# A change to a kernel

A Trainium2 kernel in raw Bass. Each change is traced through the code before it is run; then its result is given, and at the end why.

## The inputs

From the reference program:

~~~python
kernel_name = 'mk_vit_tower_postln_d1_tok_img1024_r4_8a078d'
~~~

The reference program's inputs, by name, type and shape:

~~~text
x: float32 [16, 3, 96, 96]
L0_tok_W: float32 [768, 256]
L0_attn_ln1_g: float32 [256]
L0_attn_ln1_b: float32 [256]
L0_attn_Wqkv: float32 [256, 768]
L0_attn_bqkv: float32 [768]
L0_attn_Wo: float32 [256, 256]
L0_attn_bo: float32 [256]
L0_attn_ln2_g: float32 [256]
L0_attn_ln2_b: float32 [256]
L0_attn_W1: float32 [256, 1024]
L0_attn_b1: float32 [1024]
L0_attn_W2: float32 [1024, 256]
L0_attn_b2: float32 [256]
L0_ffn_W1: float32 [8, 256, 1024]
L0_ffn_b1: float32 [8, 1024]
L0_ffn_W2: float32 [8, 1024, 256]
L0_ffn_b2: float32 [8, 256]
L0_ffn_Wr: float32 [256, 8]
L0_ffn_br: float32 [8]
~~~

## The kernel

This version passes the check below. Parts that the changes do not touch are left out, as marked.

~~~python
from contextlib import ExitStack
import numpy as np
import concourse.bass as bass
from concourse.bass import ds
from concourse import mybir
ALU = mybir.AluOpType
ACT = mybir.ActivationFunctionType
F32 = mybir.dt.float32
BF16 = mybir.dt.bfloat16
I32 = mybir.dt.int32
AX = mybir.AxisListType.X
P = 128
IMGS, SEQ, D, H, HD = 16, 36, 256, 16, 16
TOK = IMGS * SEQ
KT = D // P
TILES = [(t, min(P, TOK - t)) for t in range(0, TOK, P)]
NT = len(TILES)
PATCH_K = 3 * 16 * 16 // P
F = 1024
FT = F // P
E = 8
PAIRS = IMGS // 2
EARLY_IMGS = 2 * P // SEQ // 2 * 2
HG = 3
GROUPS = [(o, min(HG, H - o)) for o in range(0, H, HG)]
VW = HD + 1
HB = 3 * HG
OT_AT = 2 * HB * VW
HO = 2 * HB
CH = P
NCH = (TOK - E) // CH + E
EXP_W = KT * F + FT * D
ROW_W = D + 2
EPS = 1e-5
NEG = -1e30
def const_layout():
    at, out = 0, {}
    for name, w in (("ident", P), ("headmask", 4), ("cos", NT * HD), ("sin", NT * HD), ("before", P), ("ones", P),
                    ("vmask", H * VW), ("causal", 8 * SEQ), ("id64", 64), ("tokno", NT), ("thr", E * NT),
                    ("earlier", E * E), ("chunkno", (NCH + 1) * E), ("slotno", CH), ("eidx", E)):
        out[name] = (at, at + w)
        at += w
    return out, at
def shape_constants():
# ... lines 45 to 47 left out
    def put(name, a):
        lo, hi = lay[name]
        c[:, lo:hi] = np.broadcast_to(a, (P,) + a.shape[1:]).reshape(P, hi - lo)
# ... lines 51 to 64 left out
    put("causal", np.tile(ca, (1, 8)))
    put("id64", (q[:, None] == np.arange(64)[None, :]).astype(np.float32))
    put("tokno", p[:, None] + P * np.arange(NT)[None, :] + 1.0)
    put("thr", np.tile(CH * np.arange(NT), E)[None, :])
# ... lines 69 to 73 left out
def tower(nc, xT_d, tokw_d, wqkv_d, wo_d, w1_d, w2_d, we_d, wr_d, b1_d, rows_d, cols_d, eb_d, const_d, out_d):
    ctx = ExitStack()
    with ctx:
        def sb(name, shape, dt=F32):
            return ctx.enter_context(nc.sbuf_tensor(name, shape, dt))
        def sem(name):
            return ctx.enter_context(nc.semaphore(name))
        lay, cw = const_layout()
        const = sb("const", [P, cw])
        def cst(name):
            return const[:, lay[name][0]:lay[name][1]]
        ident = cst("ident")
        xs_dram = nc.dram_tensor("chunk_rows", [(NCH + 1) * CH, ROW_W], F32, kind="Internal").ap()
        eb_dram = nc.dram_tensor("expert_bias_parts", [3, E * D], BF16, kind="Internal").ap()
        v_dram = nc.dram_tensor("v_scratch", [TOK, D], F32, kind="Internal").ap()
        RES = 2
# ... lines 90 to 92 left out
        def carve(n):
            at[0] += n
            assert at[0] <= (E - RES) * EXP_W
            return early[:, at[0] - n:at[0]]
# ... lines 97 to 115 left out
        res = sb("res", [P, NT, D])
        mid = sb("mid", [P, NT, D])
        pay = sb("pay", [P, NT, ROW_W])
        x2 = carve(NT * D).rearrange("p (i c) -> p i c", i=NT)
# ... lines 120 to 122 left out
        mv = sb("mv", [P, NT, 2])
        nw = sb("nw", [P, 4, NT])
# ... lines 125 to 130 left out
        QTW = TOK + 32
# ... lines 132 to 148 left out
        EBP = E * D // P
# ... lines 150 to 170 left out
        score = [ctx.enter_context(nc.psum_tensor(f"bank{b}{b + 1}", [P, 1024], F32)) for b in (0, 2)]
        bank = [score[b // 2][:, (b % 2) * 512:(b % 2 + 1) * 512] for b in range(4)]
        bank45 = ctx.enter_context(nc.psum_tensor("bank45", [P, 1024], F32))
        bank += [bank45[:, 0:512], bank45[:, 512:1024]]
        bank67 = ctx.enter_context(nc.psum_tensor("bank67", [P, 1024], F32))
# ... lines 176 to 187 left out
        pl = sem("pl")
# ... lines 189 to 211 left out
        oT_mm = sem("oT_mm")
        oT_ready = sem("oT_ready")
        mid_ready = sem("mid_ready")
        wo_mm = sem("wo_mm")
        x2_ready = sem("x2_ready")
        hx_ready = sem("hx_ready")
        up_mm = sem("up_mm")
# ... lines 219 to 225 left out
        eb_rest = sem("eb_rest")
        ebp_out = sem("ebp_out")
        ebr_in = sem("ebr_in")
        zero_ready = sem("zero_ready")
        rows_cleared = sem("rows_cleared")
        bf_ready = sem("bf_ready")
        logit_mm = sem("logit_mm")
        shift_ready = sem("shift_ready")
        expl_ready = sem("expl_ready")
        onehot_ready = sem("onehot_ready")
        rank_mm = sem("rank_mm")
        stat_ready = sem("stat_ready")
        row_ready = sem("row_ready")
        pay_ready = sem("pay_ready")
        meta_ready = sem("meta_ready")
        xs_out = sem("xs_out")
        x0_in = sem("x0_in")
        xe_in = sem("xe_in")
        xeT_mm = sem("xeT_mm")
        xeT_ready = sem("xeT_ready")
        perm_ready = sem("perm_ready")
        b1s_ready = sem("b1s_ready")
        w1s_ready, eup_mm, gh_ready, eh_ready = ([sem(f"{name}{s}") for s in range(2)] for name in
                                                 ("w1s_ready", "eup_mm", "gh_ready", "eh_ready"))
        ey_mm = sem("ey_mm")
        xk_ready = sem("xk_ready")
        y_room = sem("y_room")
        eout_ready = sem("eout_ready")
        store_begun = sem("store_begun")
        eout_room = sem("eout_room")
        estep = [sem(f"estep{j}") for j in range(14)]
        block = ctx.enter_context(nc.Block())
        def inverse_root(eng, link, vh, y, a, b, var):
            link(eng.tensor_scalar(vh, var, EPS, -0.5, ALU.add, ALU.mult))
            link(eng.tensor_scalar(y.bitcast(I32), vh.bitcast(I32), -0.5, float(0x5F3759DF - 0x40400000),
                                   ALU.mult, ALU.add))
            for _ in range(3):
                if y.shape[1] == 1:
                    link(eng.scalar_tensor_tensor(out=b, in0=y, scalar=y, in1=vh, op0=ALU.mult, op1=ALU.mult))
                else:
                    link(eng.tensor_tensor(a, y, y, ALU.mult))
                    link(eng.tensor_tensor(b, a, vh, ALU.mult))
                link(eng.scalar_tensor_tensor(out=y, in0=b, scalar=1.5, in1=y, op0=ALU.add, op1=ALU.mult))
        def chunks_in_use(eng):
            eng.wait_ge(meta_ready, 2)
            return eng.value_load(metai[0:1, NCH + 1:NCH + 2], min_val=1, max_val=NCH)
        @block.sync
        def _(sp):
            for k in range(PATCH_K):
                sp.dma_start(xT[:, k, :], xT_d[:, k, :]).then_inc(xt_in[k], 16)
                sp.dma_start(tokw[:, k, :], tokw_d[:, k, :]).then_inc(xt_in[k], 16)
            sp.dma_start(const[:, :], const_d).then_inc(const_in, 16)
            sp.dma_start(cols[:, :], cols_d).then_inc(const_in, 16)
            sp.dma_start(rows[:, :], rows_d.broadcast_to((P, 5 * D + E))).then_inc(rows_in, 16)
            sp.dma_start(wqkv[:, :, :], wqkv_d).then_inc(wqkv_in, 16)
# ... lines 281 to 290 left out
            for i, (t0, n) in enumerate(TILES):
                sp.wait_ge(vt_ready, i + 1)
                sp.dma_start(v_dram[t0:t0 + n, :], vt[0:n, i, :]).then_inc(vt_out[i], 16)
                if i in (2, NT - 1):
                    part = 0 if i == 2 else 1
                    lo, hi = (0, EARLY_IMGS) if part == 0 else (EARLY_IMGS, IMGS)
                    for t in range(2) if part == 0 else range(2, NT):
                        sp.wait_ge(vt_out[t], 16)
                    for j in range(HG):
                        sp.dma_start(vrep[SEQ * j:SEQ * (j + 1), lo:hi, :],
                                     v_dram.rearrange("(i k) c -> k i c", k=SEQ)[:, lo:hi, :])\
                            .then_inc(vrep_in[part], 16)
            for e in range(RES):
                sp.dma_start(we[:, e * EXP_W:(e + 1) * EXP_W], we_d[e]).then_inc(we_in[e], 16)
            sp.wait_ge(eb_split, 3)
            sp.dma_start(eb_dram.rearrange("s (p c) -> p s c", p=P), ebp[:, :, :]).then_inc(ebp_out, 16)
            sp.wait_ge(av_mm, PAIRS)
            sp.wait_ge(ebp_out, 16)
            for e in range(RES, E - 1):
                sp.dma_start(we[:, e * EXP_W:(e + 1) * EXP_W], we_d[e]).then_inc(we_in[e], 16)
            sp.wait_ge(oT_ready, PAIRS)
            sp.dma_start(ebr, eb_dram).then_inc(ebr_in, 16)
            sp.wait_ge(up_mm, 2 * FT)
# ... lines 314 to 326 left out
        def _(pe):
            def transpose_tile(l, i):
                t0, n = TILES[i]
                b = bank[(1 if l == 2 else 5) + i % 2]
                pe.wait_ge(nrm_ready[l], i + 1)
                if i >= 2:
                    pe.wait_ge(nT_ready[l], i - 1)
                for k in range(KT):
                    last = pe.transpose(b[:, k * P:k * P + n], nrm[l][0:n, i, k * P:(k + 1) * P], ident[0:n, 0:n])
                last.then_inc(nT_mm[l], 1)
            def embed(i, k):
                t0, n = TILES[i]
                last = pe.matmul(bank[i][0:n, 0:D], xT[:, k, t0:t0 + n], tokw[:, k, :],
                                 start=(k == 0), stop=(k == PATCH_K - 1))
                if k == PATCH_K - 1:
                    last.then_inc(tok_mm, 1)
# ... lines 343 to 368 left out
            def project_v(i):
                t0, n = TILES[i]
                dst = bank[6 if i == NT - 1 else 2 * (i % 2) + 1]
                for k in range(KT):
                    last = pe.matmul(dst[0:n, 0:D], nT[:, k, t0:t0 + n], wqkv[:, k, 2 * D:3 * D],
                                     start=(k == 0), stop=(k == KT - 1))
                last.then_inc(v_mm, 1)
            def turn_qk(i):
                t0, n = TILES[i]
                pe.wait_ge(rope_ready, i + 1)
                if i == 0:
                    pe.wait_ge(res_ready, NT)
                else:
                    pe.wait_ge(qT_ready, i)
                    pe.wait_ge(km_ready, i)
                for j, dst in enumerate((bank[4][:, 0:P], bank[4][:, P:2 * P], bank[7][:, 0:P], bank[4][:, 2 * P:3 * P])):
                    last = pe.transpose(dst[:, 0:n], ropec[0:n, i % 2, j * P:(j + 1) * P], ident[0:n, 0:n])
                last.then_inc(qkT_mm, 1)
            transpose_tile(0, 1)
            for i in range(NT):
                project_qk(i)
                if i < NT - 1:
                    project_v(i)
                if i + 2 < NT:
                    transpose_tile(0, i + 2)
                if i >= 1:
                    turn_qk(i - 1)
            def scores(p):
                tiles = -(-min((2 * p + 1) * SEQ + 64, TOK) // P)
                pe.wait_ge(qT_ready, tiles)
                pe.wait_ge(km_ready, tiles)
                if p == 0:
                    pe.wait_ge(mask_ready, 2)
                    pe.wait_ge(qk_ready, NT)
                    pe.wait_ge(vt_ready, NT - 1)
                if p == PAIRS - 1:
                    pe.wait_ge(qpad_ready, 1)
                if p >= 2:
                    pe.wait_ge(dif_ready, p - 1)
                for half in range(2):
                    r = slice(64 * half, 64 * half + 64)
                    for im in range(2):
                        pe.matmul(bank[2 * (p % 2) + half][64 * im:64 * im + 64, 0:8 * SEQ], id64[r, :], caus[r, :],
                                  start=True, stop=False, skip_group_check=True)
                for t in range(KT):
                    for half in range(2):
                        r = slice(64 * half, 64 * half + 64)
                        for im in range(2):
                            q0 = (2 * p + im) * SEQ
                            last = pe.matmul(bank[2 * (p % 2) + half][64 * im:64 * im + 64,
                                                                      t * 4 * SEQ:(t + 1) * 4 * SEQ],
                                             qT[r, t, q0:q0 + 64], km[r, t, :, q0:q0 + SEQ],
                                             start=False, stop=True, skip_group_check=True)
                last.then_inc(score_mm, 1)
            def turn_probs(p):
                pe.wait_ge(prob_ready, p + 1)
                if p >= 1:
                    pe.wait_ge(pT_ready, p)
                else:
                    pe.wait_ge(nT_ready[0], NT)
                    pe.wait_ge(qT_ready, NT)
                    pe.wait_ge(km_ready, NT)
                for g, (o, nh) in enumerate(GROUPS):
                    last = pe.transpose(bank45[0:nh * SEQ, g * P:(g + 1) * P],
                                        prob[:, p % 2, o * SEQ:(o + nh) * SEQ], ident)
                last.then_inc(pT_mm, 1)
            def values(p):
                pe.wait_ge(pT_ready, p + 1)
                pe.wait_ge(vb_ready, p + 2)
                if p == 0:
                    pe.wait_ge(vt_ready, NT)
                if 1 <= p < PAIRS - 1:
                    pe.wait_ge(on_ready, p)
                    pe.wait_ge(oT_ready, p)
                for g, (o, nh) in enumerate(GROUPS):
                    dst = bank[(4 if p == PAIRS - 1 else 6) + g // 3][:, 0:2 * HB * VW].rearrange("p (i n) -> p i n", i=2)
                    last = pe.matmul(dst[:, :, (g % 3) * HG * VW:(g % 3 + 1) * HG * VW], pT[0:nh * SEQ, p % 2, g, :],
                                     vb[0:nh * SEQ, 2 * p:2 * p + 2, o:o + HG, :].rearrange("p i o c -> p i (o c)"),
                                     start=True, stop=True)
                last.then_inc(av_mm, 1)
            def turn_out(p):
                pe.wait_ge(on_ready, p + 1)
                if p == PAIRS - 1:
                    pe.wait_ge(oT_ready, p)
                for k in range(KT):
                    last = pe.transpose(bank[6 + k][:, OT_AT:OT_AT + P], on[:, p % 2, k * P:(k + 1) * P], ident)
                last.then_inc(oT_mm, 1)
            def out_proj(i):
                t0, n = TILES[i]
                if i == 0:
                    pe.wait_ge(mlp_in, 64)
                    pe.wait_ge(dif_ready, PAIRS)
                if i == 3:
                    pe.wait_ge(pT_ready, PAIRS)
                pe.wait_ge(oT_ready, -(-(t0 + n) // (2 * SEQ)))
                for k in range(KT):
                    last = pe.matmul(bank[i][0:n, 0:D], oT[:, k, t0:t0 + n], wo[:, k, :],
                                     start=(k == 0), stop=(k == KT - 1))
                last.then_inc(wo_mm, 1)
            project_v(NT - 1)
            scores(0)
            scores(1)
            turn_qk(NT - 1)
            scores(2)
            turn_probs(0)
            for p in range(2, PAIRS):
                if p >= 3:
                    scores(p)
                    turn_out(p - 3)
                turn_probs(p - 1)
                values(p - 2)
            out_proj(0)
            out_proj(1)
            turn_out(PAIRS - 3)
            turn_probs(PAIRS - 1)
            values(PAIRS - 2)
            values(PAIRS - 1)
            out_proj(2)
            turn_out(PAIRS - 2)
            turn_out(PAIRS - 1)
            out_proj(3)
            for i in range(3):
                transpose_tile(1, i)
            out_proj(4)
            HT = TOK // 2
            half_tiles = [-(-HT * (s + 1) // P) for s in range(2)]
            for s in range(2):
                pe.wait_ge(nT_ready[1], half_tiles[s])
                for j in range(FT):
                    q = s * FT + j
                    if q == 0:
                        pe.wait_ge(x2_ready, NT)
                    if q == FT - 3:
                        for i in range(half_tiles[0], NT):
                            transpose_tile(1, i)
                    if q >= 4:
                        pe.wait_ge(hid_ready, q - 3)
                    for k in range(KT):
                        last = pe.matmul(bank[q % 4][:, 0:HT], w1[:, k, j * P:(j + 1) * P],
                                         nT[:, k, s * HT:(s + 1) * HT], start=(k == 0), stop=(k == KT - 1))
                    last.then_inc(up_mm, 1)
            for i, (t0, n) in enumerate(TILES):
                pe.wait_ge(hid_ready, FT if t0 + n <= HT else 2 * FT)
                if i == 1:
                    pe.wait_ge(nT_ready[1], NT)
                for j in range(FT):
                    last = pe.matmul(bank[(4 + i) % 8][0:n, 0:D], hidT[:, j, t0:t0 + n], w2[:, j, :],
                                     start=(j == 0), stop=(j == FT - 1))
                last.then_inc(down_mm, 1)
            def logits(i):
                t0, n = TILES[i]
                if i == 0:
                    pe.wait_ge(rows_in, 16)
                pe.matmul(bank[3][0:n, i * E:(i + 1) * E], cst("ones")[0:1, 0:n], rows[0:1, 5 * D:],
                          start=True, stop=False)
                pe.wait_ge(nT_ready[2], i + 1)
                for k in range(KT):
                    last = pe.matmul(bank[3][0:n, i * E:(i + 1) * E], nT[:, k, t0:t0 + n], wr[:, k, :],
                                     start=False, stop=(k == KT - 1))
                return last
            transpose_tile(2, 0)
# ... lines 530 to 536 left out
            for i in range(NT + 1):
                for j in range(min(i + 1, NT)):
                    last = pe.matmul(bank[4][:, i * E:(i + 1) * E], beforeb[:, :] if j == i else onesb[:, :],
                                     onehotb[:, j, :], start=(j == 0), stop=(j == min(i, NT - 1)))
            last.then_inc(rank_mm, 1)
            def turn_rows(c):
                pe.wait_ge(xe_in, 16 * c)
                for k in range(KT):
                    last = pe.transpose(bank[5][:, k * P:(k + 1) * P], xe[:, k * P:(k + 1) * P], ident)
                last.then_inc(xeT_mm, 1)
            def expert_up(c, first=False):
                pe.wait_ge(xeT_ready, c + 1)
                for s in range(2):
                    pe.wait_ge(w1s_ready[s], c + 1)
                    if not first:
                        pe.wait_ge(gh_ready[s], c)
                    for j in range(4):
                        for k in range(KT):
                            at = (2 * s + k) * 512 + j * P
                            last = pe.matmul(bank[s][:, j * P:(j + 1) * P], w1s[:, at // D, at % D:at % D + P],
                                             xeT[:, k, :], start=(k == 0), stop=(k == KT - 1))
                    last.then_inc(eup_mm[s], 1)
            def expert_down(done, e, dst=bank[6], last_chunk=False):
                hidden, ready = (gh, gh_ready) if last_chunk else (eh, eh_ready)
                pe.wait_ge(ready[0], done)
                if not last_chunk:
                    pe.wait_ge(y_room, done)
                pe.matmul(dst[:, 0:D], onesb[0:3, :], ebr[:, ds(e * D, D)], start=True, stop=False)
                for j in range(FT):
                    if j == 4:
                        pe.wait_ge(ready[1], done)
                    last = pe.matmul(dst[:, 0:D], hidden[:, j, :], we[:, ds(e * EXP_W + KT * F + j * D, D)],
                                     start=False, stop=(j == FT - 1))
                last.then_inc(ey_mm, 1)
            pe.wait_ge(perm_ready, 1)
# ... lines 572 to 578 left out
            def expert_of(c):
                return pe.value_load(metai[0:1, ds(c, 1)], min_val=0, max_val=E - 1)
            pe.wait_ge(ebr_in, 16)
            for e in range(E):
                pe.wait_ge(we_in[e], 16)
            expert_up(0, first=True)
            turn_rows(1)
            expert_up(1)
            turn_rows(2)
            expert_down(1, expert_of(0))
            with pe.Fori(2, NCH) as c:
                with pe.If(c < n_chunks):
                    expert_up(c)
                    turn_rows(c + 1)
                    expert_down(c, expert_of(c - 1))
            expert_down(n_chunks, expert_of(n_chunks - 1), bank[7], last_chunk=True)
        @block.vector
        def _(v):
            count = [0]
            def link(ins):
                count[0] += 1
                ins.then_inc(dve, 1)
                v.wait_ge(dve, count[0])
            def stats(src, i):
                n = TILES[i][1]
                link(v.bn_stats(bst[0:n, i, :], src[0:n, i, :]))
                v.bn_aggr(mv[0:n, i, :], bst[0:n, i, :]).then_inc(stat_ready, 1)
            seen = [0]
            def normalise(l, src, lo, hi):
                seen[0] += hi - lo
                v.wait_ge(stat_ready, seen[0])
                vh, y, a, b = (nw[:, j, lo:hi] for j in range(4))
                inverse_root(v, link, vh, y, a, b, mv[:, lo:hi, 1])
                for i in range(lo, hi):
                    n = TILES[i][1]
                    v.tensor_scalar(nrm[l][0:n, i, 0:D], src[0:n, i, :], mv[0:n, i, 0:1], nw[0:n, 1, i:i + 1],
                                    ALU.subtract, ALU.mult).then_inc(nrm_ready[l], 1)
            def empty_qk(i):
                n = TILES[i][1]
                v.wait_ge(qk_mm, i + 1)
                if i == 0:
                    v.wait_ge(rows_in, 16)
                if i >= 2:
                    v.wait_ge(ropec_ready, i - 1)
                v.tensor_tensor(qk[0:n, i % 2, :], bank[2 * (i % 2)][0:n, :], rows[0:n, 0:2 * D],
                                ALU.add).then_inc(qk_ready, 1)
            def empty_v(i):
                n = TILES[i][1]
                src = bank[6 if i == NT - 1 else 2 * (i % 2) + 1]
                v.wait_ge(v_mm, i + 1)
                v.tensor_tensor(vt[0:n, i, :], src[0:n, 0:D], rows[0:n, 2 * D:3 * D],
                                ALU.add).then_inc(vt_ready, 1)
            def rotate(i):
                n = TILES[i][1]
                v.wait_ge(qk_ready, i + 1)
                if i >= 2:
                    v.wait_ge(rope_ready, i - 1)
                q4 = qk[0:n, i % 2, :].rearrange("p (h a c) -> p h a c", a=2, c=HD // 2)
                s4 = ropes[0:n, i % 2, :].rearrange("p (h a c) -> p h a c", a=2, c=HD // 2)
                sn = cst("sin")[0:n, i * HD:(i + 1) * HD].rearrange("p (o a c) -> p o a c", o=1, a=2)
                for a in range(2):
                    last = v.tensor_tensor(s4[:, :, a, :], q4[:, :, 1 - a, :],
                                           sn[:, :, a, :].broadcast_to((n, 2 * H, HD // 2)), ALU.mult)
                last.then_inc(ropes_ready, 1)
            def mask_keys(i):
                t0, n = TILES[i]
                v.wait_ge(qkT_mm, i + 1)
                src = bank[7][:, 0:n].rearrange("p (o n) -> p o n", o=1).broadcast_to((P, 4, n))
                hm = cst("headmask").rearrange("p (h o) -> p h o", o=1).broadcast_to((P, 4, n))
                v.tensor_tensor(km[:, 0, :, t0:t0 + n], src, hm, ALU.mult).then_inc(km_ready, 1)
            link(v.memset(mv[:, :, :], 1.0))
            link(v.memset(onehotb[:, :, :], 0.0))
            for lo, hi in ((0, 1), (1, 3), (3, NT)):
                for i in range(lo, hi):
                    v.wait_ge(res_ready, i + 1)
                    stats(res, i)
                normalise(0, res, lo, hi)
            v.wait_ge(const_in, 32)
            for i in range(NT):
                empty_qk(i)
                if i < NT - 1:
                    empty_v(i)
                rotate(i)
                if i >= 1:
                    mask_keys(i - 1)
            empty_v(NT - 1)
            def soft_in(p):
                v.wait_ge(score_mm, p + 1)
                if p >= 2:
                    v.wait_ge(prob_ready, p - 1)
                s4 = score[p % 2][:, :].rearrange("p (b n) -> p b n", b=2)[:, :, 0:8 * SEQ]\
                    .rearrange("p b (h k) -> p b h k", k=SEQ)
                link(v.tensor_reduce(mx[:, p % 2, :].rearrange("p (b h) -> p b h", b=2), s4, AX, ALU.max))
                v.tensor_tensor(dif[:, p % 2, :].rearrange("p (b h k) -> p b h k", b=2, k=SEQ), s4,
                                mx[:, p % 2, :].rearrange("p (b h o) -> p b h o", b=2, o=1)
                                .broadcast_to((P, 2, 8, SEQ)), ALU.subtract).then_inc(dif_ready, 1)
            def soft_out(p):
                v.wait_ge(av_mm, p + 1)
                if p >= 2:
                    v.wait_ge(oT_mm, p - 1)
                o4 = (bank45 if p == PAIRS - 1 else bank67)[:, :].rearrange("p (b n) -> p b n", b=2)[:, :, 0:2 * HB * VW]\
                    .rearrange("p b (i o c) -> p b i o c", i=2, c=VW)
                for im in range(2):
                    r = slice(64 * im, 64 * im + 64)
                    last = v.reciprocal(rinv[r, p % 2, :].rearrange("p (b h) -> p b h", b=2), o4[r, :, im, :, HD])
                link(last)
                for im in range(2):
                    r = slice(64 * im, 64 * im + 64)
                    last = v.tensor_tensor(
                        on[r, p % 2, :].rearrange("p (b o c) -> p b o c", b=2, c=HD), o4[r, :, im, :, 0:HD],
                        rinv[r, p % 2, :].rearrange("p (b h o) -> p b h o", b=2, o=1)
                        .broadcast_to((64, 2, HB, HD)), ALU.mult)
                last.then_inc(on_ready, 1)
            def add_x2(i):
                n = TILES[i][1]
                v.wait_ge(wo_mm, i + 1)
                v.wait_ge(mid_ready, i + 1)
                v.tensor_tensor(x2[0:n, i, :], bank[i][0:n, 0:D], mid[0:n, i, :], ALU.add).then_inc(x2_ready, 1)
                v.wait_ge(x2_ready, i + 1)
                stats(x2, i)
            soft_in(0)
            mask_keys(NT - 1)
            for p in range(1, PAIRS + 2):
                if p < PAIRS:
                    soft_in(p)
                if p == PAIRS:
                    add_x2(0)
                    add_x2(1)
                if p >= 2:
                    soft_out(p - 2)
            add_x2(2)
            normalise(1, x2, 0, 3)
            for i in range(3, NT):
                add_x2(i)
            normalise(1, x2, 3, NT)
            v.wait_ge(rows_cleared, 16)
            for lo, hi in ((0, NT - 2), (NT - 2, NT - 1), (NT - 1, NT)):
                for i in range(lo, hi):
                    n = TILES[i][1]
                    v.wait_ge(down_mm, i + 1)
                    v.wait_ge(hx_ready, i + 1)
                    link(v.tensor_tensor(mid[0:n, i, :], bank[(4 + i) % 8][0:n, 0:D], res[0:n, i, :], ALU.add))
                    stats(mid, i)
                normalise(2, mid, lo, hi)
            lgb = [P, NT, E]
            v.tensor_copy(pay[:, :, D + 1], cst("tokno")).then_inc(pay_ready, 1)
            v.wait_ge(logit_mm, 1)
            full = NT - 1
            last_n = TILES[full][1]
            lgp = bank[3][:, 0:NT * E].rearrange("p (i e) -> p i e", e=E)
            link(v.tensor_reduce(lmax[:, :], lgp, AX, ALU.max))
            top = lmax[:, :].rearrange("p (i o) -> p i o", o=1).broadcast_to(lgb)
            link(v.tensor_tensor(first[:, :, :], lgp, top, ALU.is_equal))
            v.tensor_tensor(lg[:, :, :], lgp, top, ALU.subtract).then_inc(shift_ready, 1)
            eidx = cst("eidx").rearrange("p (o e) -> p o e", o=1).broadcast_to(lgb)
            link(v.scalar_tensor_tensor(out=first[:, :, :], in0=first[:, :, :], scalar=-float(E), in1=eidx,
                                        op0=ALU.mult, op1=ALU.add))
            link(v.tensor_reduce(row[:, :], first[:, :, :], AX, ALU.min))
            chosen = row[:, :].rearrange("p (i o) -> p i o", o=1).broadcast_to(lgb)
# ... lines 738 to 741 left out
            v.wait_ge(expl_ready, 1)
            link(v.tensor_reduce(gate[:, :], lg[:, :, :], AX, ALU.add))
            v.reciprocal(pay[:, :, D], gate[:, :]).then_inc(pay_ready, 1)
            v.wait_ge(rank_mm, 1)
# ... lines 746 to 748 left out
            link(v.tensor_tensor(t5, counts.broadcast_to((P, E, NT)), cst("thr").rearrange("p (e j) -> p e j", e=E),
                                 ALU.is_gt))
            link(v.tensor_reduce(cnt[:, 1, :], t5, AX, ALU.add))
            t8 = tmp[:, 0:E * E].rearrange("p (a b) -> p a b", a=E)
            link(v.tensor_tensor(t8, cnt[:, 1, :].rearrange("p (o e) -> p o e", o=1).broadcast_to((P, E, E)),
                                 cst("earlier").rearrange("p (a b) -> p a b", a=E), ALU.mult))
            link(v.tensor_reduce(cnt[:, 3, :], t8, AX, ALU.add))
            link(v.scalar_tensor_tensor(out=first[:, :, :],
                                        in0=cnt[:, 3, :].rearrange("p (o e) -> p o e", o=1).broadcast_to(lgb),
                                        scalar=float(CH), in1=ranks, op0=ALU.mult, op1=ALU.add))
            link(v.tensor_tensor(first[:, :, :], first[:, :, :], onehot[:, :, :], ALU.mult))
            link(v.tensor_reduce(row[:, :], first[:, :, :], AX, ALU.add))
            v.tensor_copy(rowi[:, :], row[:, :]).then_inc(row_ready, 1)
# ... lines 762 to 769 left out
            link(v.tensor_reduce(meta[:, :], tc, AX, ALU.add))
            v.tensor_scalar(metai[:, 0:NCH + 1], meta[:, :], float(E - 1), None, ALU.min).then_inc(meta_ready, 1)
            v.tensor_copy(metai[:, NCH + 1:NCH + 2], cnt[:, 2, E - 1:E]).then_inc(meta_ready, 1)
            n_chunks = chunks_in_use(v)
            def keep_rows(c):
                v.wait_ge(xeT_mm, c + 1)
                v.tensor_copy(xeT[:, :, :].rearrange("p k n -> p (k n)"), bank[5][:, 0:2 * P]).then_inc(xeT_ready, 1)
                v.tensor_copy(xk[:, ds(((c + 1) % 4) * ROW_W, ROW_W)], xe).then_inc(xk_ready, 1)
            def keep_hidden(done, before=None):
                for s in range(2):
                    v.wait_ge(gh_ready[s], done)
                    if before is not None and s == 0:
                        v.wait_ge(ey_mm, before)
                    v.tensor_copy(eh[:, 4 * s:4 * s + 4, :], gh[:, 4 * s:4 * s + 4, :]).then_inc(eh_ready[s], 1)
            def step(j, done, ins):
                ins.then_inc(estep[j], 1)
                v.wait_ge(estep[j], done)
            def finish(done, b=0):
                kept = (done % 4) * ROW_W
                at_step = [0]
                z, st = ez[b], est[:, b, :]
                def link_step(ins):
                    step(at_step[0], done, ins)
                    at_step[0] += 1
# ... lines 794 to 796 left out
                v.scalar_tensor_tensor(out=z, in0=bank[6 + b][:, 0:D], scalar=xk[:, ds(kept + D, 1)],
                                       in1=xk[:, ds(kept, D)], op0=ALU.mult, op1=ALU.add).then_inc(y_room, 1)
                v.wait_ge(y_room, done + 1)
                link_step(v.bn_stats(st[:, 0:6], z))
# ... lines 801 to 803 left out
                v.scalar_tensor_tensor(out=eti[:, b:b + 1], in0=xk[:, ds(kept + D + 1, 1)], scalar=-1.0,
                                       in1=st[:, 12:13], op0=ALU.add, op1=ALU.add).then_inc(eout_ready, 1)
                v.tensor_scalar(eout[b], z, st[:, 6:7], st[:, 9:10], ALU.subtract, ALU.mult).then_inc(eout_ready, 1)
            v.sem_inc(y_room, 1)
            v.sem_inc(eout_room, 1)
# ... lines 809 to 825 left out
        def _(a):
            def keep_tokens(i):
                n = TILES[i][1]
                a.wait_ge(tok_mm, i + 1)
                a.activation(res[0:n, i, :], bank[i][0:n, 0:D], ACT.Copy).then_inc(res_ready, 1)
            def affine_T(l, i, g, b):
                t0, n = TILES[i]
                a.wait_ge(nT_mm[l], i + 1)
                for k in range(KT):
                    last = a.activation(nT[:, k, t0:t0 + n], bank[5 + i % 2][:, k * P:k * P + n], ACT.Identity,
                                        scale=cols[:, g * KT + k:g * KT + k + 1],
                                        bias=cols[:, b * KT + k:b * KT + k + 1])
                last.then_inc(nT_ready[l], 1)
            def copy_qT(i):
                t0, n = TILES[i]
                a.wait_ge(qkT_mm, i + 1)
                for h in range(4):
                    a.activation(km[:, 1, h, t0:t0 + n], bank[4][:, 2 * P:2 * P + n], ACT.Copy,
                                 scale=cst("headmask")[:, h:h + 1])
                a.activation(qT[:, :, t0:t0 + n], bank[4][:, 0:2 * P].rearrange("p (t n) -> p t n", t=KT)[:, :, 0:n],
                             ACT.Copy).then_inc(qT_ready, 1)
            for i in range(NT - 1):
                keep_tokens(i)
            a.wait_ge(const_in, 32)
            affine_T(0, 0, 0, 1)
            keep_tokens(NT - 1)
            affine_T(0, 1, 0, 1)
            for i in range(NT):
                if i + 2 < NT:
                    affine_T(0, i + 2, 0, 1)
                if i >= 1:
                    copy_qT(i - 1)
            copy_qT(NT - 1)
            def exps(p):
                a.wait_ge(dif_ready, p + 1)
                if p >= 2:
                    a.wait_ge(pT_mm, p - 1)
                a.activation(prob[:, p % 2, :], dif[:, p % 2, :], ACT.Exp, scale=float(HD) ** -0.5)\
                    .then_inc(prob_ready, 1)
            def copy_pT(p):
                a.wait_ge(pT_mm, p + 1)
                if p >= 2:
                    a.wait_ge(av_mm, p - 1)
                full = len(GROUPS) - 1
                a.activation(pT[0:HG * SEQ, p % 2, 0:full, :].rearrange("p g n -> p (g n)"),
                             bank45[0:HG * SEQ, 0:full * P], ACT.Copy)
                nh = GROUPS[full][1]
                a.activation(pT[0:nh * SEQ, p % 2, full, :], bank45[0:nh * SEQ, full * P:(full + 1) * P],
                             ACT.Copy).then_inc(pT_ready, 1)
            def copy_oT(p):
                a.wait_ge(oT_mm, p + 1)
                src = bank67[:, :].rearrange("p (t n) -> p t n", t=KT)[:, :, OT_AT:OT_AT + P]\
                    .rearrange("p t (i q) -> p t i q", i=2)[:, :, :, 0:SEQ]
                dst = oT[:, :, 2 * p * SEQ:(2 * p + 2) * SEQ].rearrange("p t (i q) -> p t i q", i=2)
                a.activation(dst, src, ACT.Copy).then_inc(oT_ready, 1)
            for p in range(PAIRS + 3):
                if p >= 3:
                    copy_oT(p - 3)
                if 2 <= p <= PAIRS:
                    copy_pT(p - 1)
                if p < PAIRS:
                    exps(p)
                if p == 1:
                    copy_pT(0)
            HT = TOK // 2
# ... lines 891 to 910 left out
            def stage(s, e):
                a.activation(w1s[:, 4 * s:4 * s + 4, :].rearrange("p k n -> p (k n)"),
                             we[:, ds(e * EXP_W + s * KT * 512, KT * 512)], ACT.Copy).then_inc(w1s_ready[s], 1)
            def stage_bias(e):
                a.activation(b1s[:, :], b1[:, ds(e * FT, FT)], ACT.Copy).then_inc(b1s_ready, 1)
# ... lines 916 to 929 left out
            def expert_of(c):
                return a.value_load(metai[0:1, ds(c, 1)], min_val=0, max_val=E - 1)
# ... lines 932 to 936 left out
            stage_bias(expert_of(0))
            gelu(0, True)
            with a.Fori(1, NCH) as c:
                with a.If(c < n_chunks):
                    gelu(c, False)
        @block.gpsimd
        def _(g):
            g.memset(zero, 0.0).then_inc(zero_ready, 1)
            g.wait_ge(const_in, 32)
            g.tensor_copy(beforeb[:, :], cst("before")).then_inc(bf_ready, 1)
            g.tensor_copy(onesb[:, :], cst("ones")).then_inc(bf_ready, 1)
            g.tensor_copy(caus[:, :], cst("causal")).then_inc(mask_ready, 1)
            g.tensor_copy(id64[:, :], cst("id64")).then_inc(mask_ready, 1)
            g.memset(qT[:, :, TOK:QTW], 0.0).then_inc(qpad_ready, 1)
            for i, (t0, n) in enumerate(TILES):
                g.wait_ge(qk_ready, i + 1)
                if i >= 2:
                    g.wait_ge(qkT_mm, i - 1)
                cs = cst("cos")[0:n, i * HD:(i + 1) * HD].rearrange("p (o c) -> p o c", o=1).broadcast_to((n, 2 * H, HD))
                g.tensor_tensor(ropec[0:n, i % 2, :].rearrange("p (h c) -> p h c", c=HD),
                                qk[0:n, i % 2, :].rearrange("p (h c) -> p h c", c=HD), cs, ALU.mult)\
                    .then_inc(ropec_ready, 1)
                g.wait_ge(ropec_ready, i + 1)
                g.wait_ge(ropes_ready, i + 1)
                g.tensor_tensor(ropec[0:n, i % 2, :], ropec[0:n, i % 2, :], ropes[0:n, i % 2, :],
                                ALU.add).then_inc(rope_ready, 1)
            R = HG * SEQ
            vm = cst("vmask")[0:R, :].rearrange("p (i o c) -> p i o c", i=1, c=VW)
            g.tensor_copy(vb[0:R, :, 0:H, HD], vm[:, :, :, HD].broadcast_to((R, IMGS, H)))
            g.memset(vb[0:R, :, H:HO, 0:HD], 0.0)
            g.memset(vb[0:R, :, H:HO, HD], 1.0).then_inc(vb_ready, 1)
            for p in range(PAIRS):
                if p == 0:
                    g.wait_ge(vrep_in[0], 16 * HG)
                if 2 * p == EARLY_IMGS:
                    g.wait_ge(vrep_in[1], 16 * HG)
                src = vrep[0:R, 2 * p:2 * p + 2, :].rearrange("p i (o c) -> p i o c", c=HD)
                g.tensor_tensor(vb[0:R, 2 * p:2 * p + 2, 0:H, 0:HD], src, vm[:, :, :, 0:HD].broadcast_to((R, 2, H, HD)), ALU.mult)\
                    .then_inc(vb_ready, 1)
            g.wait_ge(eb_in, 16)
            for s in range(3):
                g.tensor_copy(ebp[:, s, :], ebf[:, s, :]).then_inc(eb_split, 1)
                g.wait_ge(eb_split, s + 1)
                if s < 2:
                    g.tensor_tensor(ebf[:, s + 1, :], ebf[:, s, :], ebp[:, s, :], ALU.subtract).then_inc(eb_rest, 1)
                    g.wait_ge(eb_rest, s + 1)
            for i, (t0, n) in enumerate(TILES):
                g.wait_ge(res_ready, i + 1)
                g.tensor_tensor(mid[0:n, i, :], res[0:n, i, :], rows[0:n, 3 * D:4 * D], ALU.add).then_inc(mid_ready, 1)
            for i, (t0, n) in enumerate(TILES):
                g.wait_ge(x2_ready, i + 1)
                g.tensor_tensor(res[0:n, i, :], res[0:n, i, :], x2[0:n, i, :], ALU.add).then_inc(pl, 1)
                g.wait_ge(pl, i + 1)
                g.tensor_tensor(res[0:n, i, :], res[0:n, i, :], rows[0:n, 4 * D:5 * D], ALU.add).then_inc(hx_ready, 1)
            g.wait_ge(row_ready, 1)
            g.wait_ge(pay_ready, 2)
            g.wait_ge(rows_cleared, 16)
            for i, (t0, n) in enumerate(TILES):
                g.indirect_dma_start(xs_dram, bass.IndirectOffsetOnAxis(rowi[0:n, i:i + 1], 0), pay[0:n, i, :], None)\
                    .then_inc(xs_out, 16)
            n_chunks = chunks_in_use(g)
            def store(done, b=0):
                g.wait_ge(eout_ready, 2 * done)
                g.sem_inc(store_begun, 1)
                g.indirect_dma_start(out_d, bass.IndirectOffsetOnAxis(eti[:, b:b + 1], 0), eout[b], None,
                                     bounds_check=TOK - 1, oob_is_err=False).then_inc(out_st, 16)
                if b == 0:
                    g.wait_ge(out_st, 16 * done)
                    g.sem_inc(eout_room, 1)
            store(1)
            with g.Fori(2, NCH + 1) as c:
# ... lines 1008 to 1013 left out
def kernel(x, L0_tok_W, L0_attn_ln1_g, L0_attn_ln1_b, L0_attn_Wqkv, L0_attn_bqkv, L0_attn_Wo, L0_attn_bo,
# ... lines 1015 to 1018 left out
    def on_partitions(w):
        w = np.asarray(w)
        return w.reshape(-1, P, w.shape[-1]).transpose(1, 0, 2)
    heads = [t * 8 + half * 4 + h4 for half in range(2) for t in range(2) for h4 in range(4)]
    slot_cols = np.concatenate([np.arange(h * HD, (h + 1) * HD) for h in heads])
# ... lines 1024 to 1042 left out
    args = [nc.dram_tensor(k + "_in", a.shape, F32, kind="ExternalInput").ap() for k, a in arrays.items()]
    out = nc.dram_tensor("out", (TOK, D), F32, kind="ExternalOutput").ap()
# ... lines 1045 to 1048 left out
~~~

## The check

Each version is built for the chip and then run in the instruction-level simulator with its race detector on. The run must end, and the outputs must be finite and agree with the reference within bounds. A version can fail by a data race, a semaphore race, a deadlock, NaN or inf, wrong values, a read of memory that it has not written, or a refusal by the build. The simulator fills memory that was never written with NaN and refuses most reads of bytes that still belong to an earlier tile.

## Change 1, to the kernel above

~~~diff
--- before.py
+++ after.py
@@ -235,6 +235,7 @@
         onehot_ready = sem("onehot_ready")
         rank_mm = sem("rank_mm")
         stat_ready = sem("stat_ready")
+        root_ready = sem("root_ready")
         row_ready = sem("row_ready")
         pay_ready = sem("pay_ready")
         meta_ready = sem("meta_ready")
@@ -255,17 +256,21 @@
         eout_room = sem("eout_room")
         estep = [sem(f"estep{j}") for j in range(14)]
         block = ctx.enter_context(nc.Block())
-        def inverse_root(eng, link, vh, y, a, b, var):
+        def inverse_root(eng, link, vh, y, a, b, var, fused=True):
             link(eng.tensor_scalar(vh, var, EPS, -0.5, ALU.add, ALU.mult))
             link(eng.tensor_scalar(y.bitcast(I32), vh.bitcast(I32), -0.5, float(0x5F3759DF - 0x40400000),
                                    ALU.mult, ALU.add))
             for _ in range(3):
-                if y.shape[1] == 1:
+                if fused and y.shape[1] == 1:
                     link(eng.scalar_tensor_tensor(out=b, in0=y, scalar=y, in1=vh, op0=ALU.mult, op1=ALU.mult))
                 else:
                     link(eng.tensor_tensor(a, y, y, ALU.mult))
                     link(eng.tensor_tensor(b, a, vh, ALU.mult))
-                link(eng.scalar_tensor_tensor(out=y, in0=b, scalar=1.5, in1=y, op0=ALU.add, op1=ALU.mult))
+                if fused:
+                    link(eng.scalar_tensor_tensor(out=y, in0=b, scalar=1.5, in1=y, op0=ALU.add, op1=ALU.mult))
+                else:
+                    link(eng.tensor_scalar(b, b, 1.5, None, ALU.add))
+                    link(eng.tensor_tensor(y, b, y, ALU.mult))
         def chunks_in_use(eng):
             eng.wait_ge(meta_ready, 2)
             return eng.value_load(metai[0:1, NCH + 1:NCH + 2], min_val=1, max_val=NCH)
@@ -391,8 +396,8 @@
                     project_v(i)
                 if i + 2 < NT:
                     transpose_tile(0, i + 2)
-                if i >= 1:
-                    turn_qk(i - 1)
+                if i >= 2:
+                    turn_qk(i - 2)
             def scores(p):
                 tiles = -(-min((2 * p + 1) * SEQ + 64, TOK) // P)
                 pe.wait_ge(qT_ready, tiles)
@@ -466,6 +471,7 @@
                                      start=(k == 0), stop=(k == KT - 1))
                 last.then_inc(wo_mm, 1)
             project_v(NT - 1)
+            turn_qk(NT - 2)
             scores(0)
             scores(1)
             turn_qk(NT - 1)
@@ -486,18 +492,20 @@
             out_proj(2)
             turn_out(PAIRS - 2)
             turn_out(PAIRS - 1)
+            transpose_tile(1, 0)
             out_proj(3)
-            for i in range(3):
-                transpose_tile(1, i)
+            pe.wait_ge(oT_ready, PAIRS)
+            transpose_tile(1, 1)
             out_proj(4)
+            transpose_tile(1, 2)
             HT = TOK // 2
             half_tiles = [-(-HT * (s + 1) // P) for s in range(2)]
             for s in range(2):
                 pe.wait_ge(nT_ready[1], half_tiles[s])
                 for j in range(FT):
                     q = s * FT + j
-                    if q == 0:
-                        pe.wait_ge(x2_ready, NT)
+                    if q < 4:
+                        pe.wait_ge(x2_ready, q + 1)
                     if q == FT - 3:
                         for i in range(half_tiles[0], NT):
                             transpose_tile(1, i)
@@ -509,6 +517,8 @@
                     last.then_inc(up_mm, 1)
             for i, (t0, n) in enumerate(TILES):
                 pe.wait_ge(hid_ready, FT if t0 + n <= HT else 2 * FT)
+                if i == 0:
+                    pe.wait_ge(x2_ready, NT)
                 if i == 1:
                     pe.wait_ge(nT_ready[1], NT)
                 for j in range(FT):
@@ -599,16 +609,19 @@
                 count[0] += 1
                 ins.then_inc(dve, 1)
                 v.wait_ge(dve, count[0])
+            seen = [0]
             def stats(src, i):
                 n = TILES[i][1]
+                seen[0] += 1
                 link(v.bn_stats(bst[0:n, i, :], src[0:n, i, :]))
                 v.bn_aggr(mv[0:n, i, :], bst[0:n, i, :]).then_inc(stat_ready, 1)
-            seen = [0]
-            def normalise(l, src, lo, hi):
-                seen[0] += hi - lo
-                v.wait_ge(stat_ready, seen[0])
-                vh, y, a, b = (nw[:, j, lo:hi] for j in range(4))
-                inverse_root(v, link, vh, y, a, b, mv[:, lo:hi, 1])
+            def normalise(l, src, lo, hi, by_pool=0):
+                if by_pool:
+                    v.wait_ge(root_ready, by_pool)
+                else:
+                    v.wait_ge(stat_ready, seen[0])
+                    vh, y, a, b = (nw[:, j, lo:hi] for j in range(4))
+                    inverse_root(v, link, vh, y, a, b, mv[:, lo:hi, 1])
                 for i in range(lo, hi):
                     n = TILES[i][1]
                     v.tensor_scalar(nrm[l][0:n, i, 0:D], src[0:n, i, :], mv[0:n, i, 0:1], nw[0:n, 1, i:i + 1],
@@ -652,16 +665,22 @@
                 for i in range(lo, hi):
                     v.wait_ge(res_ready, i + 1)
                     stats(res, i)
-                normalise(0, res, lo, hi)
+                if lo < 3:
+                    normalise(0, res, lo, hi)
             v.wait_ge(const_in, 32)
             for i in range(NT):
                 empty_qk(i)
+                if i == 0:
+                    rotate(i)
+                    normalise(0, res, 3, NT, by_pool=1)
                 if i < NT - 1:
                     empty_v(i)
-                rotate(i)
-                if i >= 1:
-                    mask_keys(i - 1)
+                if i > 0:
+                    rotate(i)
+                if i >= 2:
+                    mask_keys(i - 2)
             empty_v(NT - 1)
+            mask_keys(NT - 2)
             def soft_in(p):
                 v.wait_ge(score_mm, p + 1)
                 if p >= 2:
@@ -706,8 +725,9 @@
                     add_x2(1)
                 if p >= 2:
                     soft_out(p - 2)
+            normalise(1, x2, 0, 2, by_pool=2)
             add_x2(2)
-            normalise(1, x2, 0, 3)
+            normalise(1, x2, 2, 3)
             for i in range(3, NT):
                 add_x2(i)
             normalise(1, x2, 3, NT)
@@ -719,7 +739,9 @@
                     v.wait_ge(hx_ready, i + 1)
                     link(v.tensor_tensor(mid[0:n, i, :], bank[(4 + i) % 8][0:n, 0:D], res[0:n, i, :], ALU.add))
                     stats(mid, i)
-                normalise(2, mid, lo, hi)
+                if lo != NT - 2:
+                    normalise(2, mid, lo, hi)
+            normalise(2, mid, NT - 2, NT - 1, by_pool=3)
             lgb = [P, NT, E]
             v.tensor_copy(pay[:, :, D + 1], cst("tokno")).then_inc(pay_ready, 1)
             v.wait_ge(logit_mm, 1)
@@ -853,8 +875,9 @@
             for i in range(NT):
                 if i + 2 < NT:
                     affine_T(0, i + 2, 0, 1)
-                if i >= 1:
-                    copy_qT(i - 1)
+                if i >= 2:
+                    copy_qT(i - 2)
+            copy_qT(NT - 2)
             copy_qT(NT - 1)
             def exps(p):
                 a.wait_ge(dif_ready, p + 1)
@@ -948,6 +971,17 @@
             g.tensor_copy(caus[:, :], cst("causal")).then_inc(mask_ready, 1)
             g.tensor_copy(id64[:, :], cst("id64")).then_inc(mask_ready, 1)
             g.memset(qT[:, :, TOK:QTW], 0.0).then_inc(qpad_ready, 1)
+            count = [0]
+            def link(ins):
+                count[0] += 1
+                ins.then_inc(pl, 1)
+                g.wait_ge(pl, count[0])
+            def roots(lo, hi, stats):
+                g.wait_ge(stat_ready, stats)
+                vh, y, a, b = (nw[:, j, lo:hi] for j in range(4))
+                inverse_root(g, link, vh, y, a, b, mv[:, lo:hi, 1], fused=False)
+                g.sem_inc(root_ready, 1)
+            roots(3, NT, NT)
             for i, (t0, n) in enumerate(TILES):
                 g.wait_ge(qk_ready, i + 1)
                 if i >= 2:
@@ -983,11 +1017,12 @@
             for i, (t0, n) in enumerate(TILES):
                 g.wait_ge(res_ready, i + 1)
                 g.tensor_tensor(mid[0:n, i, :], res[0:n, i, :], rows[0:n, 3 * D:4 * D], ALU.add).then_inc(mid_ready, 1)
+            roots(0, 2, NT + 2)
             for i, (t0, n) in enumerate(TILES):
                 g.wait_ge(x2_ready, i + 1)
-                g.tensor_tensor(res[0:n, i, :], res[0:n, i, :], x2[0:n, i, :], ALU.add).then_inc(pl, 1)
-                g.wait_ge(pl, i + 1)
+                link(g.tensor_tensor(res[0:n, i, :], res[0:n, i, :], x2[0:n, i, :], ALU.add))
                 g.tensor_tensor(res[0:n, i, :], res[0:n, i, :], rows[0:n, 4 * D:5 * D], ALU.add).then_inc(hx_ready, 1)
+            roots(NT - 2, NT - 1, 3 * NT - 1)
             g.wait_ge(row_ready, 1)
             g.wait_ge(pay_ready, 2)
             g.wait_ge(rows_cleared, 16)
~~~

### Trace

1. Hunks in order.
 - New semaphore `root_ready`.
 - `inverse_root` gains `fused`; unfused uses `tensor_scalar` plus `tensor_tensor`.
 - PE: `turn_qk` lags by two tiles (banks 4, 7); `turn_qk(NT - 2)` follows `project_v(NT - 1)`.
 - PE: `transpose_tile(1, 0..2)` interleaved with `out_proj(3)`, `out_proj(4)` (banks 5, 6, 3, 4), with a wait on `oT_ready`.
 - PE: `x2_ready` wait split over q < 4, the full wait moved to the first down matmul.
 - Vector: `seen` counted in `stats`; `normalise` gains `by_pool`; tiles 3-4 of layer 0, 0-1 of layer 1 and 3 of layer 2 take Pool roots; `rotate` and `mask_keys` reordered.
 - ACT: `copy_qT` lags by two.
 - Pool: `link` on `pl`; `roots` at three points on `nw` and `mv`.

2. Sizes: TOK = 576, NT = 5, tile 4 has 64 rows. PAIRS = 8, FT = 8, HT = 288, `half_tiles` = [3, 5].

3. Do the lagged turns deadlock? PE runs qk(2), v(2), transpose(0,4), turn_qk(0); then qk(3), v(3), turn_qk(1); then qk(4), turn_qk(2); then v(4), turn_qk(3), scores(0), scores(1), turn_qk(4). Pool at i=2 waits `qkT_mm` 1, which turn_qk(0) supplies after needing only `rope_ready` 1. Vector trip 2 ends with `mask_keys(0)` (`qkT_mm` 1), so `km_ready` 1 meets turn_qk(1). At trip 4, `empty_qk(4)` needs `ropec_ready` 3, from Pool trip 2. `mask_keys(3)` precedes `soft_in(0)`, so `km_ready` 4 frees turn_qk(4). ACT does `copy_qT(0)` after `affine_T(0, 4)`, and transpose(0,4) comes before turn_qk(0) on PE. No cycle appears in the printed lines.

4. Is bank 1 free when `project_v(2)` rewrites it? `project_v` itself prints no wait, and turn_qk(0), whose `rope_ready` wait formerly came before it, now comes after. The waits of `project_qk` are left out, so this stays undecided and carries no weight.

5. Layer 0 Pool roots: `roots(3, NT, NT)` waits `stat_ready` 5, the five `stats(res, i)`. `mv` rows 64-127 of tile 4 hold the linked memset 1.0. Vector reaches `normalise(0, res, 3, NT, by_pool=1)` after `empty_qk(0)`, which needs `qk_mm` 1 only; PE can give it before transpose(0,3). Every Pool step in `roots` goes through `link`, with a semaphore wait after each, which meets the Trainium skill's GPSIMD warning that consecutive Pool instructions are not a barrier. `g.sem_inc(root_ready, 1)` follows the last wait. The increments come from Pool alone, so values 1, 2, 3 are unambiguous. Operands are SBUF only, as Pool requires.

6. Layer 1 counts: `roots(0, 2, NT + 2)` waits 7, which is five plus x2 tiles 0 and 1. Vector does `add_x2(0)`, `add_x2(1)` at p = 8, needing `mid_ready`, which Pool raised just before. Nrm order stays 0, 1, then 2, then 3, 4, so the counting wait in `transpose_tile(1, i)` names the right tile. `normalise(1, x2, 2, 3)` writes `nw` column 2 while Pool owns 0:2; disjoint.

7. Banks in the tail of attention. transpose(1,0) writes bank 5 after turn_out(7), which waited `on_ready` 8, so `soft_out(7)` has left banks 4-5. transpose(1,1) writes bank 6 after `pe.wait_ge(oT_ready, PAIRS)`, closing against `copy_oT(7)`. transpose(1,2) reuses bank 5 after `nT_ready[1]` 1. out_proj(4) takes bank 4, already vacated.

8. Up projections: q = 0..3 overwrite banks 0..3, holding out_proj(0..3); the wait `pe.wait_ge(x2_ready, q + 1)` covers each. Bank 4 is next written by the first down matmul, after `x2_ready` 5. Transposes of tiles 3 and 4 at q = 5 use banks 6 and 5 with `nT_ready[1]` 2 and 3. Closed.

9. Layer 2 counts: `roots(NT - 2, NT - 1, 3 * NT - 1)` waits 14 = 5 + 5 + mid tiles 0..3, so tile 3's statistics exist. It sits after the `hx_ready` loop, so vector is not starved. Vector's own root for tile 4 uses column 4, Pool's column 3.

10. Does the order of layer 2 rows still match the count on `nrm_ready[2]`? The groups are (0,3), (3,4), (4,5). `if lo != NT - 2:` skips the middle one. Thus `normalise(2, mid, 0, 3)` raises `nrm_ready[2]` to 3, `normalise(2, mid, 4, 5)` raises it to 4 by writing tile 4, and only then `normalise(2, mid, NT - 2, NT - 1, by_pool=3)` writes tile 3 and raises it to 5.

11. The reader: `transpose_tile` has `pe.wait_ge(nrm_ready[l], i + 1)`. For l = 2, i = 3 the value is 4. It is met when tile 4 has been written, while `nrm[2][0:128, 3, 0:D]` is not yet written. Does another wait close it? `if i >= 2: pe.wait_ge(nT_ready[l], i - 1)` asks for 2, tiles 0 and 1 only. `root_ready` is waited by vector alone. So PE's read of tile 3 is concurrent with vector's `tensor_scalar` into tile 3, or ahead of it if Pool's root is late.

12. Could the left-out lines after `transpose_tile(2, 0)` order it? They are unchanged and served a row order of 0..4; a transpose of tile 4 ahead of tile 3 would be needed for protection, and `logits(i)` counts `nT_ready[2]` as i + 1, which suggests ascending order. Those lines are not printed, so a small doubt remains.

13. What shows first? Reader and writer are on different engines with no wait between them, and the first normalised row of tile 3 may also be unwritten SBUF. Vector issues the tile 3 write right after tile 4 if `root_ready` is already 3, so the two accesses nearly coincide. An unwritten read or NaN is the second possibility; the unordered pair exists on every schedule.

14. Weighing: the other moved waits close, bank 1 in step 4 is undecided, and the swapped order of layer 2 breaks the counting semaphore. The forecast is a data race between PE's transpose of tile 3 and vector's late write of it.

Verdict before the run: it fails with a data race (chance of passing: 7 in 100).

### Result

The version failed with a data race.

~~~text
RaceCondition: Single-core race (core 0)
READ(pay) without proper synchronization with prior op WRITE(pay) which is DVE instruction #187, but this READ is only synchronized with DVE instructions through #186.
Prior Instruction I-1501 : DVE TensorScalarPtr wait:S[root_ready]>=3 out=[dt.float32@pay_set+774:[[1290, 128], [1, 256]]] in=[dt.float32@mid_set+768:[[1280, 128], [1, 256]], dt.float32@mv_set+6:[[10, 128], [1, 1]], dt.float32@nw_set+8:[[20, 128], [1, 1]]] op0=AluOpType.subtract reverse0=False op1=AluOpType.mult reverse1=False apply_transpose=False is_tensor_scalar_addr=False is_scalar_tensor_tensor=False is_tensor_tensor_scan=False negate_second_output=False  update:S[nrm_ready2]++1
Current Instruction I-718 :  PE Matmult wait:S[nT_ready2]>=2 out=[dt.float32@bank23_set:[[1024, 128], [1, 128]]] in=[dt.float32@const_set:[[1521, 128], [1, 128]], dt.float32@pay_set+774:[[1290, 128], [1, 128]]] start_tensor_calc=True stop_tensor_calc=True is_transpose=True tile_size=(128, 128) tile_position=(0, 0) 
~~~

## Trying a fix

Steps 10 and 11 found it: `pay_set+774` is row 3 of `nrm[2]` (3 * 258), and I-1501, gated by `root_ready` 3, is its late fifth write; I-718 is the transpose of tile 3. The repair must write tile 3 before tile 4; layers 0 and 1 already ascend.

~~~diff
--- before.py
+++ after.py
@@ -740,7 +740,8 @@
                     link(v.tensor_tensor(mid[0:n, i, :], bank[(4 + i) % 8][0:n, 0:D], res[0:n, i, :], ALU.add))
                     stats(mid, i)
+                if lo == NT - 1:
+                    normalise(2, mid, NT - 2, NT - 1, by_pool=3)
                 if lo != NT - 2:
                     normalise(2, mid, lo, hi)
-            normalise(2, mid, NT - 2, NT - 1, by_pool=3)
             lgb = [P, NT, E]
             v.tensor_copy(pay[:, :, D + 1], cst("tokno")).then_inc(pay_ready, 1)
~~~

Tile 3 now raises `nrm_ready[2]` to 4 and tile 4 raises it to 5, so the count names the right row. Pool needs `stat_ready` 14, which `stats(mid, 3)` gives before vector waits for `root_ready` 3, so no cycle forms. `stats(mid, 4)` still precedes that wait, and Pool keeps the root of tile 3. The remaining risk is a second fault after the transposes or in Pool's root values, which looks small. Chance of passing: 90 in 100.

The patched version passed the check.

The run confirms that writing tile 3 before tile 4 removes the race and that no second fault follows in the check; the patched version was not run on a chip. The patch cures the fault. The try says that the repair must write tile 3 before tile 4, but that is not the only repair: PE could instead wait for `nrm_ready[2]` 5 before it transposes tile 3. Pool keeps the root of tile 3, which can still overlap `stats(mid, 4)`, but vector's own root for tile 4 now comes after the `root_ready` wait, so that overlap is given up.

## Why change 1 failed

The rule is that a counting semaphore carries a number of increments, not a row's name: a wait for i + 1 protects row i by itself only if row i's increment is always among the first i + 1. The wait here is `pe.wait_ge(nrm_ready[l], i + 1)`.

Before the change, `normalise(2, mid, lo, hi)` ran for every group in ascending order, so the fourth increment was tile 3's.

A chip could give wrong values: per the Trainium skill's architecture page, engines run in parallel and synchronise only through semaphores, so PE may transpose stale `pay` rows (not run).

The trace in hindsight. The forecast was right, and steps 10 and 11 decided it. Two earlier steps leave out a wait. Step 3 says that `turn_qk(0)` needs only `rope_ready` 1, though for i = 0 it also has `pe.wait_ge(res_ready, NT)`. Step 5 says that `empty_qk(0)` needs `qk_mm` 1 only, though for i = 0 it also has `v.wait_ge(rows_in, 16)`. Neither omission bears on the fault. The result settles step 12's doubt: the left-out lines do not order the read. Step 12 is too strict in saying that a transpose of tile 4 ahead of tile 3 would be needed for protection: any wait before the read that is met only after tile 3's write, such as one for `nrm_ready[2]` 5, would also have ordered it. It also shows that `nrm[2]` lies in `pay`, whose definition as `nrm[2]` is not printed. Step 13's alternative of an unwritten read did not come first. Step 4 rested on the left-out `project_qk` and was left undecided; the patched version keeps that order, and its pass closes the matter for the checker only.

To carry over. When a producer's writes may come in a new order, for instance because part of the work has moved to another engine, list the order in which the increments of a counting semaphore now come, and check that each wait for i + 1 still means item i was written.
